# A change to a kernel

A Trainium2 kernel in raw Bass. Each change is traced through the code before it is run; then its result is given, and at the end why.

## The inputs

From the reference program:

~~~python
kernel_name = 'mk_cond_resid_d2_seqx_r8_08b205'
~~~

The reference program's inputs, by name, type and shape:

~~~text
x: float32 [128, 32, 256]
cond_2048: float32 [128, 256]
L0_cond_W_emb: float32 [256, 512]
L0_cond_b_emb: float32 [512]
L0_cond_g_norm: float32 [256]
L0_cond_W_qkv: float32 [256, 768]
L0_cond_g_q: float32 [16]
L0_cond_g_k: float32 [16]
L0_cond_W_out: float32 [256, 256]
L1_cond_W_ih: float32 [256, 768]
L1_cond_W_hh: float32 [256, 768]
L1_cond_b_ih: float32 [768]
L1_cond_b_hh: float32 [768]
~~~

## The kernel

This version passes the check below. Parts that the changes do not touch are left out, as marked.

~~~python
from contextlib import ExitStack
import concourse.bass as bass
from concourse import mybir
F32 = mybir.dt.float32
F32R = mybir.dt.float32r
ALU = mybir.AluOpType
ACT = mybir.ActivationFunctionType
AX_X = mybir.AxisListType.X
P = 128
B, T, D = 128, 32, 256
HEADS, DH = 16, 16
KC = D // P
GB = P // T
NG = B // GB
HC = HEADS // KC
PB = 32
# ... lines 17 to 19 left out
VW = DH + 1
# ... lines 21 to 24 left out
PE_X2T, PE_V, PE_S, PE_PV, PE_QKT, PE_OUT, PE_XT, PE_QK = 11, 4, 7, 8, 5, 10, 2, 3
ACT_LN, ACT_V, ACT_X2T, ACT_QKT, ACT_EXP, ACT_SQX, ACT_SQK, ACT_OT, ACT_XN, ACT_XHAT = 1, 4, 11, 5, 7, 0, 3, 9, 2, 1
DVE_QKN, DVE_SS, DVE_OT, DVE_MAX, DVE_RCP, DVE_XMOD, DVE_RES, DVE_O, DVE_PT = 4, 3, 8, 6, 7, 1, 9, 7, 6
POOL_XN, POOL_KEYS, POOL_OT, POOL_XLO, POOL_NEWTON = 3, 6, 10, 3, 1
# ... lines 29 to 33 left out
FIRST_LOOPED = 12
FIRST_SPREAD = 7
def adaptive_attention_gru(
    nc: bass.Bass, x, cond, w_emb, b_emb, g_norm, w_qkv, g_q, g_k, w_out, w_ih, w_hh, b_ih, b_hh, out,
):
    ctx = ExitStack()
    with ctx:
        def sb(name, shape, dt=F32):
            return ctx.enter_context(nc.sbuf_tensor(name, shape, dt))
        def bank(name):
            return ctx.enter_context(nc.psum_tensor(name, [P, BANK], F32))
        def sem(name):
            return ctx.enter_context(nc.semaphore(name))
        ident = sb("ident", [P, P])
        stage_w = sb("stage_w", [P, KC, 3 * D])
        stage_wo = sb("stage_wo", [P, KC, D])
        w_emb_sb = sb("w_emb_sb", [P, KC, 2 * D])
        w_hh_sb = sb("w_hh_sb", [P, KC, 3 * D])
        wqkv_hi = sb("wqkv_hi", [P, KC, 3 * D], F32R)
        wqkv_lo = sb("wqkv_lo", [P, KC, 3 * D], F32R)
        wo_parts = sb("wo_parts", [P, 2, KC, D], F32R)
        wo_hi, wo_lo = wo_parts[:, 0, :, :], wo_parts[:, 1, :, :]
        pair_hi = wo_parts
        wih_hi = sb("wih_hi", [P, KC, 3 * D], F32R)
        wih_lo = sb("wih_lo", [P, KC, 3 * D], F32R)
        vec_rows = sb("vec_rows", [8, P])
        vec_cols = sb("vec_cols", [P, 8])
# ... lines 61 to 68 stand in the diff
        parity = sb("parity", [P, 2])
        gqk_parity = sb("gqk_parity", [P, 2])
        mod_scale = sb("mod_scale", [P, KC, NG, GB])
        mod_shift = sb("mod_shift", [P, KC, NG, GB])
        condT = sb("condT", [P, KC, B])
        h = sb("h", [P, 4, D])
        hT_hi = sb("hT_hi", [P, KC, B], F32R)
        hT_lo = sb("hT_lo", [P, KC, B], F32R)
        x2_rows = w_emb_sb[:, :, :].rearrange("p c (s d) -> p (c s) d", s=2)
# ... lines 78 to 83 stand in the diff
        xn_hi = sb("xn_hi", [P, 2, D], F32R)
        xn_lo = sb("xn_lo", [P, 2, D], F32R)
        NS = 2 * HEADS + 1
# ... lines 87 to 91 left out
        newton_a = sb("newton_a", [P, 2, NS])
        newton_b = sb("newton_b", [P, 2, NS])
        rs = sb("rs", [P, 2, NS])
# ... lines 95 to 102 stand in the diff
        k_masked = operands[:, KD:KD + KM].rearrange("p (s r f) -> p s r f", s=2, r=2)
        v_rows = sb("v_rows", [P, 2, HEADS, VW])
        v_diag = sb("v_diag", [P, 4, GB, HEADS, VW])
        row_max = sb("row_max", [P, 2, HEADS])
        logits = sb("logits", [P, 2, HEADS * T])
        probsT = sb("probsT", [P, 2, HEADS, T])
# ... lines 109 to 111 left out
        oT_hi = sb("oT_hi", [P, 2, D], F32R)
        oT_lo = sb("oT_lo", [P, 2, D], F32R)
        x2 = sb("x2", [P, 4, D])
        x2T = sb("x2T", [P, KC * T * B])
        pair_lo = sb("pair_lo", [P, 2, KC, 2 * B], F32R)
        taken = [0]
        def gru_tile(*shape):
            n = 1
            for size in shape:
# ... lines 121 to 123 left out
            names = " ".join("abc"[:len(shape)])
            sizes = {k: v for k, v in zip("abc", shape)}
# ... lines 126 to 128 left out
        p_s = ctx.enter_context(nc.psum_tensor("bank3", [P, 2 * BANK], F32))
        p_o = bank("bank5")
        p_qk2 = ctx.enter_context(nc.psum_tensor("bank6", [P, 2 * BANK], F32))
# ... lines 132 to 144 left out
        ih_loaded = sem("ih_loaded")
        hh_loaded = sem("hh_loaded")
# ... lines 147 to 161 left out
        wqk_ready = sem("wqk_ready")
        wv_hi_ready = sem("wv_hi_ready")
        wv_ready = sem("wv_ready")
        wo_sum = sem("wo_sum")
        wo_hi_ready = sem("wo_hi_ready")
        wo_ready = sem("wo_ready")
        wih_hi_ready = sem("wih_hi_ready")
# ... lines 169 to 175 stand in the diff
        threes_ready = sem("threes_ready")
        first_ss = sem("first_ss")
        first_norm = sem("first_norm")
# ... lines 179 to 193 left out
        qkn_ready = sem("qkn_ready")
# ... lines 195 to 205 left out
        logits_ready = sem("logits_ready")
# ... lines 207 to 210 left out
        o_ready = sem("o_ready")
        oT_ready = sem("oT_ready")
        oT_hi_ready = sem("oT_hi_ready")
        oT_lo_ready = sem("oT_lo_ready")
        w_ps = sem("w_ps")
        x2_ready = sem("x2_ready")
# ... lines 217 to 227 left out
        h_ready = [sem(f"h_ready{c}") for c in range(KC)]
        hT_ps = [sem(f"hT_ps{c}") for c in range(KC)]
        hi_ready = [sem(f"hi_ready{c}") for c in range(KC)]
        lo_ready = [sem(f"lo_ready{c}") for c in range(KC)]
        pair_hi_ready = sem("pair_hi_ready")
        pair_lo_ready = sem("pair_lo_ready")
        y_ready = sem("y_ready")
# ... lines 235 to 237 left out
        x2_loaded = [sem(f"x2_loaded{i}") for i in range(4)]
        out_done = [sem(f"out_done{s}") for s in range(4)]
        def group(base, u, lag, count=NG):
            g = base + (u - lag)
            if isinstance(g, int) and not 0 <= g < count:
                return None
            return g
        def later(g, n):
            return not isinstance(g, int) or g >= n
        def spread(g, slot, parts):
            return (g - slot) * (8 * parts) + 16 * parts
        def pipeline(eng, body, last):
            for i in range(FIRST_LOOPED):
                body(i - i % UNROLL, i % UNROLL)
            with eng.Fori(FIRST_LOOPED // UNROLL, NG // UNROLL) as q:
                for u in range(UNROLL):
# ... lines 254 to 261 stand in the diff
            return min(g + n, NG) if isinstance(g, int) else g + n
        def norm_item(base, u, lag):
            n = group(base, u, lag, NG + LAG_QK)
            return None if isinstance(n, int) and n < LAG_QK else n
        def norm_columns(n):
            return 0, (NS - 1 if isinstance(n, int) and not FIRST_NORMED <= n < NG else NS)
        rz_banks = [p.rearrange("p (c f) -> p c f", c=KC)[:, :, 0:2 * P] for p in (p_qk2[:, :], p_s[:, :])]
        n_banks = [p_qkT, p_o]
        hT_banks = [p_xTw[:, 0:P], p_vx2[:, 0:P]]
        def pair_index(base, n):
            return (base // 4) * 2 + n if isinstance(base, int) else turn[0] * 2 + n
        def has_pair(base, n):
            return not isinstance(base, int) or base // 2 + n < T // 2
# ... lines 275 to 277 left out
        def gru_steps(eng, body):
            for s in range(4):
                body(0, s)
            with eng.Fori(1, T // 4 - 1) as q:
# ... lines 282 to 284 left out
            for s in range(4):
                body(T - 4, s)
        block = ctx.enter_context(nc.Block())
        @block.sync
        def _(sp):
            x_groups = x.rearrange("(g b) t d -> (b t) g d", b=GB)
            qkv_chunks = w_qkv.rearrange("(c p) n -> p c n", p=P)
            def load_x(lo, hi, loaded):
                sp.dma_start(x_in[:, lo:hi, 0:D], x_groups[:, lo:hi, :]).then_inc(loaded, 16)
            sp.dma_start(cond_sb[:, :], cond).then_inc(cond_loaded, 16)
            load_x(0, FIRST_PAIR, x_first_loaded)
            for row, vector in ((0, b_emb), (4, g_norm)):
                n = vector.shape[0] // P
                sp.dma_start(vec_rows[row:row + n, :], vector.rearrange("(n p) -> n p", p=P)).then_inc(vec_loaded, 16)
            sp.dma_start(stage_w[:, 1, 0:2 * D], qkv_chunks[:, 1, 0:2 * D]).then_inc(qk_loaded[1], 16)
            for row, gain in ((6, g_q), (7, g_k)):
                sp.dma_start(vec_rows[row:row + 1, :].rearrange("o (h d) -> o h d", d=DH),
                             gain.unsqueeze(0).unsqueeze(0).broadcast_to([1, HC, DH])).then_inc(vec_loaded, 16)
            load_x(FIRST_PAIR, 4, x_loaded[0])
            sp.wait_ge(qk_loaded[0], 16)
            sp.wait_ge(qk_loaded[1], 16)
            sp.dma_start(stage_w[:, :, 2 * D:3 * D], qkv_chunks[:, :, 2 * D:3 * D]).then_inc(wv_loaded, 16)
            load_x(4, 8, x_loaded[1])
# ... lines 308 to 317 stand in the diff
                sp.wait_ge(v_ready, v + 1)
                for b in range(GB):
                    rows = slice(T * b, T * b + T)
                    sp.dma_start(v_diag[rows, place, b, :, :].rearrange("p h f -> p (h f)"),
                                 v_rows[rows, slot, :, :].rearrange("p h f -> p (h f)"))\
                      .then_inc(v_diag_ready[slot], 16)
            def place_keys(g, slot):
                sp.wait_ge(k_masked_ready, g + 1)
                for i, (first, count) in enumerate(KEY_STRIPS):
                    rows = slice(PB * first, PB * (first + count))
                    sp.dma_start(k_diag[rows, slot, i % 2, :, :, :].rearrange("p r j k -> p (r j k)"),
                                 k_masked[rows, slot, :, :].rearrange("p r f -> p (r f)"))\
                      .then_inc(k_diag_ready[slot], 16)
            def body(base, u):
                g = group(base, u, SP_KEYS)
                if g is not None:
                    place_keys(g, (u - SP_KEYS) % 2)
                v = group(base, u, SP_V)
                if v is not None:
# ... lines 337 to 349 stand in the diff
            def load_rows(t, s):
                sp.dma_start(x2_rows[:, s, :], out[:, t, :]).then_inc(x2_loaded[s], 16)
            def store_rows(t, s):
                sp.wait_ge(y_ready, t + 1)
                sp.dma_start(out[:, t, :], x2_rows[:, s, :]).then_inc(out_done[s], 16)
            def rows(q, s):
                store_rows(q * 4 + s, s)
                if later(q, 1) or s >= 2:
                    sp.wait_ge(out_done[(s + 2) % 4], 16 * q + (16 if s >= 2 else 0))
# ... lines 359 to 361 left out
            for s in range(4):
                rows(0, s)
            with sp.Fori(1, T // 4 - 1) as q:
                for s in range(4):
                    rows(q, s)
            for s in range(2):
                rows(T // 4 - 1, s)
            store_rows(T - 2, 2)
            sp.wait_ge(last_y_ready[0], 1)
            sp.dma_start(out[:, T - 1, 0:P], x2_rows[:, 3, 0:P]).then_inc(out_done[3], 16)
            for s, done in enumerate(out_done):
                sp.wait_ge(done, 16 * (T // 4) + (16 if s == 3 else 0))
        @block.gpsimd
        def _(pool):
# ... lines 376 to 379 left out
            pool.memset(x_in[:, :, D:D + 1], (4.0 * RMS_EPS) ** 0.5 / SUM_SCALE_X).then_inc(eps_ready, 1)
# ... lines 381 to 390 left out
            def shift(g, slot):
# ... lines 392 to 396 left out
                pool.tensor_tensor(xn[:, slot, :].rearrange("p (c b t) -> p c b t", c=KC, b=GB),
                                   xmod[:, slot, :].rearrange("p (c b t) -> p c b t", c=KC, b=GB),
                                   mod_shift[:, :, g, :].unsqueeze(3).broadcast_to([P, KC, GB, T]),
                                   ALU.add).then_inc(xn_ready, 1)
# ... lines 401 to 425 left out
            def body(base, u):
# ... lines 427 to 432 left out
                o = group(base, u, POOL_OT)
                if o is not None:
                    attention_low_part(o, (u - POOL_OT) % 2)
                g = group(base, u, POOL_XLO)
                if g is not None:
                    input_low_part(g, (u - POOL_XLO) % 2)
                if turn_is(base, u, POOL_XLO):
                    second_norms()
# ... lines 441 to 460 stand in the diff
            pool.wait_ge(threes_ready, 1)
            pool.wait_ge(ones_ready, 2)
            def second_norms():
# ... lines 464 to 473 left out
            pipeline(pool, body, NG - 1 + POOL_OT)
            pool.wait_ge(x2T_ready, NG)
# ... lines 476 to 483 left out
            def step(base, s):
                t = base + s
                for c in range(KC):
# ... lines 487 to 504 stand in the diff
            act.dma_start(w_emb_sb[:, :, :], w_emb.rearrange("(c p) n -> p c n", p=P)).then_inc(emb_loaded, 16)
            act.dma_start(stage_w[:, 0, 0:2 * D], w_qkv.rearrange("(c p) n -> p c n", p=P)[:, 0, 0:2 * D])\
               .then_inc(qk_loaded[0], 16)
            act.preload_act_table_set("natural_log_exp_and_others")
            act.wait_ge(condT_ps, 1)
            act.copy(condT[:, :, :], p_w.rearrange("p (c b) -> p c b", c=KC)).then_inc(condT_ready, 1)
            def first_squares(lo, hi):
                for n in range(lo, hi):
                    if n >= 1:
                        act.wait_ge(ssx_ready, n)
                    act.activation(square_x[:, :], x_in[:, n, :], ACT.Square, scale=SUM_SCALE_X,
# ... lines 516 to 526 left out
            act.copy(vec_cols[:, :], p_o[:, 0:8]).then_inc(vec_cols_ready, 1)
            def projection_weights(c):
                act.wait_ge(qk_loaded[c], 16)
                act.copy(wqkv_hi[:, c, 0:2 * D], stage_w[:, c, 0:2 * D]).then_inc(wqk_hi_ready, 1)
# ... lines 531 to 536 left out
                act.activation(norm_first[:, 2, second], norm_first[:, 0, second], ACT.Ln).then_inc(ln_ready, LAG_QK)
                act.wait_ge(ln_ready, LAG_QK)
                act.activation(norm_first[:, 3, second], norm_first[:, 2, second], ACT.Exp, scale=-0.5)\
                   .then_inc(rs0_ready, LAG_QK)
# ... lines 541 to 560 stand in the diff
                if hi == NS:
                    act.wait_ge(ssx_ready, n + 1)
                act.activation(ln_ms[:, nslot, lo:hi], ss[:, nslot, lo:hi], ACT.Ln).then_inc(ln_ready, 1)
                act.wait_ge(ln_ready, n + 1)
                act.activation(rs0[:, nslot, lo:hi], ln_ms[:, nslot, lo:hi], ACT.Exp,
                               scale=-0.5).then_inc(rs0_ready, 1)
            def values(v, slot):
# ... lines 568 to 572 left out
                act.copy(v_rows[:, slot, :, 0:DH], p_v.rearrange("p (h d) -> p h d", h=HEADS)).then_inc(v_ready, 1)
            def result(d):
                act.wait_ge(x2T_ps, d + 1)
                act.copy(x2T[:, :].rearrange("p (c t g b) -> p c t g b", c=KC, t=T, b=GB)[:, :, :, d, :],
                         p_x2T.rearrange("p (c b t) -> p c t b", c=KC, b=GB)).then_inc(x2T_ready, 1)
            out_groups = out.rearrange("(g b) t d -> (b t) g d", b=GB)
            def store_results(o, slot):
                act.wait_ge(x2_ready, o + 1)
                groups = out_groups[:, bass.ds(o - 1, 2), :] if not isinstance(o, int) else out_groups[:, o - 1:o + 1, :]
                act.dma_start(groups, x2[:, slot - 1:slot + 1, :]).then_inc(x2_stored[slot // 2], 16)
            def queries_keys(g, slot):
# ... lines 584 to 587 left out
                act.copy(qkT[:, slot, :], p_qkT[:, :]).then_inc(qkT_ready, 1)
            def exponentials(g, slot):
                act.wait_ge(logits_ready, g + 1)
                act.activation(logits[:, slot, :], logits[:, slot, :], ACT.Exp).then_inc(probs_ready, 1)
            def input_squares(n, nslot):
                if isinstance(n, int):
                    if n % 4 == 0:
                        act.wait_ge(x_loaded[n // 4], 16)
                    if n == FIRST_LOOPED - 1:
                        for loaded in x_loaded[FIRST_LOOPED // 4:]:
                            act.wait_ge(loaded, 16)
# ... lines 599 to 615 left out
            def input_high_part(m, slot):
# ... lines 617 to 619 left out
                act.copy(xn_hi[:, slot, :], xn[:, slot, :]).then_inc(xn_hi_ready, 1)
# ... lines 621 to 632 left out
            def body(base, u):
# ... lines 634 to 644 left out
                if turn_is(base, u, NG + ACT_QKT):
# ... lines 646 to 649 left out
                g = group(base, u, ACT_EXP)
                if g is not None:
                    exponentials(g, (u - ACT_EXP) % 2)
# ... lines 653 to 658 left out
                g = group(base, u, ACT_OT)
                if g is not None:
                    attention_high_part(g, (u - ACT_OT) % 2)
# ... lines 662 to 665 left out
                if n is not None and not turn_is(base, u, ACT_XHAT + 1):
                    scaled_input(n, (u - ACT_XHAT) % 2)
                if turn_is(base, u, ACT_XHAT):
# ... lines 669 to 687 stand in the diff
                e = s % 2
                if later(t, 1):
                    for c in range(KC):
# ... lines 691 to 697 stand in the diff
                def update_gate(c):
                    act.activation(z_g[:, c, :], rz_banks[e][:, c, P:2 * P], ACT.Sigmoid).then_inc(z_ready[c], 1)
                def new_gate(c):
# ... lines 701 to 710 left out
            act.dma_start(out[:, T - 1, P:D], x2_rows[:, 3, P:D]).then_inc(out_done[3], 16)
        @block.vector
        def _(dve):
            dve.memset(operands[:, 0:KD], 0.0).then_inc(k_diag_clear, 1)
            dve.wait_ge(ident_ready, 1)
            dve.tensor_reduce(head_rows[:, :], ident[:, :].rearrange("p (h d) -> p h d", d=DH),
                              AX_X, ALU.add).then_inc(parity_step, 1)
            dve.wait_ge(parity_step, 1)
            dve.tensor_reduce(parity[:, :], head_rows[:, :].rearrange("p (n r) -> p r n", r=2),
                              AX_X, ALU.add).then_inc(parity_step, 1)
            dve.wait_ge(threes_ready, 1)
# ... lines 722 to 730 left out
            def modulation():
                dve.wait_ge(vec_cols_ready, 1)
                dve.tensor_scalar(bemb1[:, :], bemb[:, 0:KC], 1.0, None, ALU.add).then_inc(vec_ready, 1)
                dve.wait_ge(emb_ps, 1)
                dve.wait_ge(vec_ready, 1)
                for c in range(KC):
                    last = dve.tensor_scalar(mod_scale[:, c, :, :].rearrange("p g b -> p (g b)"),
                                             p_s[:, c * B:c * B + B], bemb1[:, c:c + 1], gnorm[:, c:c + 1],
                                             ALU.add, ALU.mult)
                last.then_inc(scale_ready, 1)
            def shifts_and_gains():
                for c in range(KC):
                    last = dve.tensor_scalar(mod_shift[:, c, :, :].rearrange("p g b -> p (g b)"),
                                             p_s[:, (KC + c) * B:(KC + c) * B + B], bemb[:, KC + c:KC + c + 1], None,
                                             ALU.add)
                last.then_inc(mod_ready, 1)
# ... lines 747 to 753 left out
            def projection_weights(c):
                dve.wait_ge(wqk_hi_ready, c + 1)
                dve.tensor_tensor(wqkv_lo[:, c, 0:2 * D], stage_w[:, c, 0:2 * D], wqkv_hi[:, c, 0:2 * D].bitcast(F32),
                                  ALU.subtract).then_inc(wqk_ready, 1)
            def value_weights():
                dve.wait_ge(wv_hi_ready, 1)
                dve.tensor_tensor(wqkv_lo[:, :, 2 * D:3 * D], stage_w[:, :, 2 * D:3 * D],
                                  wqkv_hi[:, :, 2 * D:3 * D].bitcast(F32), ALU.subtract).then_inc(wv_ready, 1)
            def output_weights():
                dve.wait_ge(wo_loaded, 16)
                dve.wait_ge(ident_ready, 1)
                for c in range(KC):
                    last = dve.tensor_tensor(stage_wo[:, c, c * P:c * P + P], stage_wo[:, c, c * P:c * P + P],
                                             ident[:, :], ALU.add)
                last.then_inc(wo_sum, 1)
                dve.wait_ge(wo_sum, 1)
                dve.tensor_copy(wo_hi[:, :, :], stage_wo[:, :, :]).then_inc(wo_hi_ready, 1)
# ... lines 771 to 783 stand in the diff
                                  ALU.subtract).then_inc(wih_ready, 1)
            def normalized(g, slot, nslot):
                dve.wait_ge(rs_ready, g + LAG_QK + 1)
                if later(g, 2):
                    dve.wait_ge(qkT_ps, g - 1)
                dve.tensor_tensor(qkn[:, slot, :].rearrange("p (h d) -> p h d", d=DH),
                                  p_qk[slot][:, :].rearrange("p (h d) -> p h d", d=DH),
                                  rs[:, nslot, 0:2 * HEADS].unsqueeze(2).broadcast_to([P, 2 * HEADS, DH]),
                                  ALU.mult).then_inc(qkn_ready, 1)
            def sums_of_squares(g, nslot):
                dve.wait_ge(sq_ready, g + 1)
                dve.tensor_reduce(ss[:, nslot, 0:2 * HEADS], square_qk[:, :, :],
                                  AX_X, ALU.add).then_inc(ssqk_ready, 1)
            def attention_transposed(o, slot):
                dve.wait_ge(o_ready, o + 1)
# ... lines 799 to 805 left out
            def shifted_scores(g, slot):
# ... lines 807 to 809 left out
                dve.tensor_tensor(logits[:, slot, :].rearrange("p (i h k) -> p i h k", i=2, k=T), s_heads,
                                  row_max[:, slot, :].rearrange("p (i h) -> p i h", i=2).unsqueeze(3)
                                  .broadcast_to([P, 2, HEADS // 2, T]),
                                  ALU.subtract).then_inc(logits_ready, 1)
# ... lines 814 to 817 left out
            def attention_output(o, slot):
                dve.wait_ge(inv_ready, o + 1)
                dve.tensor_tensor(o_sb[:, slot, :].rearrange("p (n d) -> p n d", d=DH), o_heads[:, :, 0:DH],
                                  inv_sum[:, slot, :].unsqueeze(2).broadcast_to([P, HEADS, DH]),
                                  ALU.mult).then_inc(o_ready, 1)
# ... lines 823 to 832 left out
            def residual(o, slot):
# ... lines 834 to 837 left out
                dve.tensor_tensor(x2[:, slot, :], p_w, x_in[:, o, 0:D], ALU.add).then_inc(x2_ready, 1)
# ... lines 839 to 844 left out
            def body(base, u):
# ... lines 846 to 862 left out
                if g is not None:
                    modulated(g, (u - DVE_XMOD) % 2)
                o = group(base, u, DVE_RES)
# ... lines 866 to 875 stand in the diff
                g = group(base, u, DVE_PT)
                if g is not None:
                    probs_transposed(g, (u - DVE_PT) % 2)
                if turn_is(base, u, 0):
                    modulation()
                if turn_is(base, u, DVE_XMOD):
                    shifts_and_gains()
                if turn_is(base, u, DVE_XMOD + 1):
                    value_weights()
                if turn_is(base, u, 5):
                    output_weights()
            pipeline(dve, body, NG - 1 + DVE_RES)
# ... lines 888 to 893 stand in the diff
                hn, xn_gate = n_banks[e][:, 0:D], n_banks[e][:, D:2 * D]
                last = isinstance(t, int) and t == T - 1
                def cols(c):
# ... lines 897 to 902 left out
                def new_input(c):
                    dve.wait_ge(rh_ready[c], t + 1)
                    dve.tensor_tensor(npre[:, c, :], xn_gate[:, cols(c)], rh[:, c, :], ALU.add)\
# ... lines 906 to 910 left out
                def new_state(c):
                    dve.wait_ge(zn_ready[c], t + 1)
                    dve.wait_ge(zh_ready[c], t + 1)
                    if c == 0 and later(t, 4):
                        dve.wait_ge(y_ready, t - 3)
                    dve.tensor_tensor(h[:, s, cols(c)], zh[:, c, :], zn[:, c, :], ALU.subtract)\
                       .then_inc(h_ready[c], 1)
                def low_state(c):
                    dve.wait_ge(hi_ready[c], t + 2)
                    dve.tensor_tensor(hT_lo[:, c, :], hT_banks[c], hT_hi[:, c, :].bitcast(F32),
                                      ALU.subtract).then_inc(lo_ready[c], 1)
                def last_output(c):
                    dve.wait_ge(h_ready[c], T)
                    if c == 0:
                        dve.wait_ge(x2_loaded[3], 16 * (T // 4))
                    dve.tensor_tensor(x2_rows[:, 3, cols(c)], h[:, 3, cols(c)], x2_rows[:, 3, cols(c)],
                                      ALU.add).then_inc(last_y_ready[c], 1)
# ... lines 928 to 934 left out
                if last:
                    last_output(0)
                new_state(1)
                if last:
                    last_output(1)
                    return
# ... lines 941 to 947 stand in the diff
            def products(dst, hi, lo, whi, wlo, start=True):
                terms = [(a[c], w[c]) for c in range(KC) for a, w in ((hi, whi), (hi, wlo), (lo, whi))]
                for i, (a, w) in enumerate(terms):
                    last = pe.matmul(dst, a, w, start=start and i == 0, stop=i == len(terms) - 1,
                                     skip_group_check=True)
                return last
            def keep_busy(tile, count):
                for _ in range(count):
# ... lines 956 to 959 left out
            for c in range(KC):
                last = pe.transpose(p_w[:, c * B:c * B + B], cond_sb[:, c * P:c * P + P], ident[:, :])
            last.then_inc(condT_ps, 1)
# ... lines 963 to 965 left out
            for m in range(2 * KC):
                for c in range(KC):
                    last = pe.matmul(p_s[:, m * B:m * B + B], w_emb_sb[:, c, m * P:m * P + P], condT[:, c, :],
                                     start=c == 0, stop=c == KC - 1)
            last.then_inc(emb_ps, 1)
# ... lines 971 to 973 left out
            def projection_input(slot):
                return ([xn_hi[:, slot, c * P:c * P + P] for c in range(KC)],
                        [xn_lo[:, slot, c * P:c * P + P] for c in range(KC)])
            def gate_columns(weights, k, block):
                if block == "n":
                    return weights[:, k, 2 * D:3 * D]
                return weights[:, k, 0:2 * D].rearrange("p (g c a) -> p c g a", g=2, c=KC)[:, block]
            def add_product(dst, moved, weights, k, block):
                if block != "n":
                    dst = dst.rearrange("p (g a) -> p g a", g=2)
                return pe.matmul(dst, moved, gate_columns(weights, k, block), start=False, stop=True,
                                 skip_group_check=True)
            def state_block(e, block):
                return n_banks[e][:, 0:D] if block == "n" else rz_banks[e][:, block, :]
            def input_block(e, block):
                return n_banks[e][:, D:2 * D] if block == "n" else rz_banks[e][:, block, :]
            def state_high(e, block, k):
                add_product(state_block(e, block), hT_hi[:, k, :], wqkv_hi, k, block)
                return add_product(state_block(e, block), hT_hi[:, k, :], wqkv_lo, k, block)
            def state_low(e, block, k):
                return add_product(state_block(e, block), hT_lo[:, k, :], wqkv_hi, k, block)
# ... lines 995 to 1013 stand in the diff
                for i, (x_part, w_part) in enumerate(terms):
                    for signal, count in ready[i]:
                        pe.wait_ge(signal, count)
                    for c in range(KC):
                        last = pe.matmul(p_qk[0][:, :], x_part[:, 0, c * P:c * P + P], w_part[:, c, 0:2 * D],
                                         start=i + c == 0, stop=i + c == len(terms), skip_group_check=True)
                last.then_inc(qk_ps, 1)
            def query_key_products(g, slot):
                if isinstance(g, int) and g == 0:
# ... lines 1023 to 1025 left out
                if later(g, 2):
                    pe.wait_ge(qkn_ready, g - 1)
                hi, lo = projection_input(slot)
                products(p_qk[slot][:, :], hi, lo, [wqkv_hi[:, c, 0:2 * D] for c in range(KC)],
                         [wqkv_lo[:, c, 0:2 * D] for c in range(KC)]).then_inc(qk_ps, 1)
            def value_projection(g, slot):
                if isinstance(g, int) and g == 0:
                    pe.wait_ge(wv_ready, 1)
# ... lines 1034 to 1036 left out
                products(p_v, hi, lo, [wqkv_hi[:, c, 2 * D:3 * D] for c in range(KC)],
                         [wqkv_lo[:, c, 2 * D:3 * D] for c in range(KC)]).then_inc(v_ps, 1)
            def input_transposes(g, slot):
# ... lines 1040 to 1042 left out
                for c in range(KC):
                    last = pe.transpose(p_xT[:, c * P:c * P + P], xhat[:, slot, c * P:c * P + P], ident[:, :])
                last.then_inc(xT_ps, 1)
            def result_transposes(d, slot):
                pe.wait_ge(x2_ready, d + 1)
# ... lines 1048 to 1050 left out
                for c in range(KC):
                    last = pe.transpose(p_x2T[:, c * P:c * P + P], x2[:, slot, c * P:c * P + P], ident[:, :])
                last.then_inc(x2T_ps, 1)
            def query_key_transposes(g, slot):
                pe.wait_ge(qkn_ready, g + 1)
                if later(g, 1):
                    pe.wait_ge(qkT_ready, g)
                for m in range(2 * KC):
                    last = pe.transpose(p_qkT[:, m * P:m * P + P], qkn[:, slot, m * P:m * P + P], ident[:, :])
                last.then_inc(qkT_ps, 1)
            def scores(g, slot):
                pe.wait_ge(k_diag_ready[slot], spread(g, slot, len(KEY_STRIPS)))
                if later(g, 1):
                    pe.wait_ge(logits_ready, g)
                pe.sem_inc(scores_clear, 1)
                for c in range(KC):
                    for b in range(GB):
                        for i in range(2):
                            rows = slice(2 * PB * i, 2 * PB * i + 2 * PB)
                            last = pe.matmul(s_tiles[i][T * b:T * b + T, c * P:c * P + P]
# ... lines 1071 to 1073 left out
                last.then_inc(s_ps, 1)
            def attention_products(g, slot, place):
                pe.wait_ge(probsT_ready, g + 1)
                pe.wait_ge(v_diag_ready[slot], spread(g, slot, GB))
                if later(g, 1):
                    pe.wait_ge(o_ready, g)
                for hq in range(HEADS // 4):
                    for j in range(4):
# ... lines 1082 to 1084 left out
                        dst = p_o[32 * j:32 * j + 32, 0:GB * HEADS // 4 * VW]\
                            .rearrange("p (b n f) -> p b n f", b=GB, f=VW)[:, :, hq, :]
                        last = pe.matmul(dst, probsT[:, slot, column, :], v_diag[:, place, :, head, :],
                                         start=True, stop=True)
                last.then_inc(o_ps, 1)
            def output_projection(g, slot):
                pe.wait_ge(oT_lo_ready, g + 1)
                pe.wait_ge(xmod_ready, capped(g, PE_OUT - PE_XT))
                if isinstance(g, int) and g == 0:
                    pe.wait_ge(wo_ready, 1)
                if later(g, 1):
                    pe.wait_ge(x2_ready, g)
# ... lines 1097 to 1100 left out
            def body(base, u):
                if turn_is(base, u, PE_QK):
# ... lines 1103 to 1115 left out
                g = group(base, u, PE_QKT)
                if g is not None:
                    query_key_transposes(g, (u - PE_QKT) % 2)
                g = group(base, u, PE_OUT)
                if g is not None:
                    output_projection(g, (u - PE_OUT) % 2)
                g = group(base, u, PE_XT)
                if g is not None:
                    input_transposes(g, (u - PE_XT) % 2)
                if turn_is(base, u, PE_QK):
                    keep_busy(p_qk[1], 9)
# ... lines 1127 to 1155 stand in the diff
                for k in range(KC):
                    for term in range(2):
                        input_term(0, 0, block, k, term)
            pe.wait_ge(pair_lo_ready, 1)
            for block, done in zip(blocks, (rz_ps[0], n_ps, rz_ps[1])):
                for k in range(KC):
                    last = input_term(0, 0, block, k, 2)
                last.then_inc(done, 1)
            def step(base, s):
                t = base + s
                e, pair_slot = s % 2, s // 2
                if isinstance(t, int) and t == 0:
                    return
# ... lines 1169 to 1176 stand in the diff
                    input_term(e, pair_slot, block, k, term)
                turned(0)
                for block, k, term in inputs[FIRST_INPUTS:]:
                    input_term(e, pair_slot, block, k, term)
                turned(1)
                pe.wait_ge(hi_ready[0], t + 1)
                state_high(e, 0, 0)
                state_high(e, "n", 0)
                pe.wait_ge(lo_ready[0], t + 1)
                state_low(e, 0, 0)
                state_low(e, "n", 0)
                pe.wait_ge(hi_ready[1], t + 1)
                state_high(e, 0, 1)
                state_high(e, "n", 1)
                pe.wait_ge(lo_ready[1], t + 1)
                state_low(e, 0, 1).then_inc(rz_ps[0], 1)
                state_low(e, "n", 1).then_inc(n_ps, 1)
                for k in range(KC):
                    state_high(e, 1, k)
                    last = state_low(e, 1, k)
                last.then_inc(rz_ps[1], 1)
# ... lines 1198 to 1200 left out
_OUTS = [((B, T, D), 'float32')]
# ... lines 1202 to 1212 left out
    for i, (shape, dtype) in enumerate(_OUTS):
# ... lines 1214 to 1218 left out
~~~

## The check

Each version is built for the chip and then run in the instruction-level simulator with its race detector on. The run must end, and the outputs must be finite and agree with the reference within bounds. A version can fail by a data race, a semaphore race, a deadlock, NaN or inf, wrong values, a read of memory that it has not written, or a refusal by the build. The simulator fills memory that was never written with NaN and refuses most reads of bytes that still belong to an earlier tile.

## Change 1, to the kernel above

~~~diff
--- before.py
+++ after.py
@@ -61,8 +61,6 @@
         bemb = vec_cols[:, 0:4]
         gnorm = vec_cols[:, 4:6]
         gq_col, gk_col = vec_cols[:, 6:7], vec_cols[:, 7:8]
-        bias_row = sb("bias_row", [1, 2, 3 * D])
-        ones_row = sb("ones_row", [1, P])
         bemb1 = sb("bemb1", [P, KC])
         gqk = sb("gqk", [P, 1])
         head_rows = sb("head_rows", [P, P // DH])
@@ -78,6 +76,9 @@
         cond_sb = h[:, 3, :]
         x_in = sb("x_in", [P, NG, D + 1])
         square_x = sb("square_x", [P, D + 1])
+        biases = x_in[:, 0:6, :].rearrange("p g d -> p (g d)")[:, 0:6 * D].rearrange("p (i f) -> p i f", i=2)
+        bias_n = biases[:, :, 2 * D:3 * D]
+        bias_rz = x_in[:, 6:8, :].rearrange("p g d -> p (g d)")[:, 0:2 * D].rearrange("p (c f) -> p c f", c=KC)
         xhat = sb("xhat", [P, 2, D])
         xmod = sb("xmod", [P, 2, D])
         xn = sb("xn", [P, 2, D])
@@ -95,8 +96,6 @@
         norm_first = sb("norm_first", [P, 7, FIRST_NORMED])
         qkn = sb("qkn", [P, 2, 2 * D])
         qkT = sb("qkT", [P, 2, 2 * D])
-        bias_rz = qkn[:, 0, :].rearrange("p (c f) -> p c f", c=KC)
-        bias_n = qkn[:, 1, :]
         KD, KM = 2 * 2 * 2 * D, 2 * 2 * D
         operands = sb("operands", [P, 14 * D])
         k_diag = operands[:, 0:KD].rearrange("p (s n r j k) -> p s n r j k", s=2, n=2, r=2, k=T)
@@ -169,7 +168,8 @@
         wih_ready = sem("wih_ready")
         whh_hi_ready = sem("whh_hi_ready")
         whh_lo_ready = sem("whh_lo_ready")
-        bias_ps = sem("bias_ps")
+        bias_ready = sem("bias_ready")
+        gates_clear = [sem(f"gates_clear{e}") for e in range(2)]
         bias_loaded = sem("bias_loaded")
         rz_set = sem("rz_set")
         n_set = sem("n_set")
@@ -254,8 +254,6 @@
                     body(q * UNROLL, u)
             for i in range(NG, last + 1):
                 body(i - i % UNROLL, i % UNROLL)
-        def capped_set(t):
-            return max(t, 1) if isinstance(t, int) else t
         def turn_is(base, u, number):
             return isinstance(base, int) and base + u == number
         def capped(g, n):
@@ -308,10 +306,6 @@
             sp.dma_start(stage_wo[:, :, :], w_out.rearrange("(c p) n -> p c n", p=P)).then_inc(wo_loaded, 16)
             for i in range(2, FIRST_SPREAD):
                 load_x(4 * i, 4 * i + 4, x_loaded[i])
-            def input_gate_weights():
-                sp.wait_ge(wqk_ready, KC)
-                sp.wait_ge(wv_ready, 1)
-                sp.dma_start(stage_w[:, :, :], w_ih.rearrange("(c p) n -> p c n", p=P)).then_inc(ih_loaded, 16)
             sp.wait_ge(k_diag_clear, 1)
             sp.wait_ge(ones_ready, 2)
             def place_values(v, slot, place):
@@ -337,13 +331,6 @@
                     place_values(v, (u - SP_V) % 2, (u - SP_V) % 4)
                 if turn_is(base, u, SP_V):
                     load_x(4 * FIRST_SPREAD, NG, x_loaded[FIRST_SPREAD])
-                if turn_is(base, u, NG):
-                    input_gate_weights()
-                if turn_is(base, u, NG + 1):
-                    sp.dma_start(w_hh_sb[:, :, :], w_hh.rearrange("(c p) n -> p c n", p=P)).then_inc(hh_loaded, 16)
-                if turn_is(base, u, NG + 2):
-                    for i, vector in enumerate((b_ih, b_hh)):
-                        sp.dma_start(bias_row[:, i, :], vector.unsqueeze(0)).then_inc(bias_loaded, 16)
             pipeline(sp, body, NG - 1 + max(SP_V, SP_KEYS))
             for stored in x2_stored:
                 sp.wait_ge(stored, 16 * (NG // 4))
@@ -441,20 +428,24 @@
                 n = norm_item(base, u, POOL_NEWTON)
                 if n is not None:
                     newton(n, (u - POOL_NEWTON) % 2)
-                if turn_is(base, u, NG - 3 + POOL_OT):
-                    state_weights(0, 0)
-                if turn_is(base, u, NG - 2 + POOL_OT):
-                    state_weights(0, 1)
-                if turn_is(base, u, NG - 1 + POOL_OT):
-                    state_weights(1, 0)
-                    state_weights(1, 1)
+                for i in range(2 * KC):
+                    if turn_is(base, u, NG + POOL_XLO + 3 + i):
+                        state_weights(i // 2, i % 2)
+                if turn_is(base, u, NG + POOL_XLO):
+                    summed_biases()
+            def summed_biases():
+                pool.wait_ge(bias_loaded, 32)
+                for c in range(KC):
+                    last = pool.tensor_tensor(bias_rz[:, c, :].rearrange("p (g a) -> p g a", g=2),
+                                              *(biases[:, i, 0:2 * D].rearrange("p (g c a) -> p c g a", g=2, c=KC)[:, c]
+                                                for i in range(2)), ALU.add)
+                last.then_inc(bias_ready, 1)
             def state_weights(k, half):
                 cols = slice(half * 3 * P, half * 3 * P + 3 * P)
-                pool.wait_ge(whh_hi_ready, 1)
+                pool.wait_ge(whh_hi_ready, k + 1)
                 pool.tensor_tensor(wqkv_lo[:, k, cols], w_hh_sb[:, k, cols], wqkv_hi[:, k, cols].bitcast(F32),
                                    ALU.subtract).then_inc(whh_lo_ready, 1)
             pool.memset(threes[:, :], 3.0).then_inc(threes_ready, 1)
-            pool.memset(ones_row[:, :], 1.0).then_inc(threes_ready, 1)
             pool.memset(square_qk[:, :, DH:DH + 1], 4.0 * RMS_EPS).then_inc(eps_ready, 1)
             pool.memset(v_rows[:, :, :, DH:VW], 1.0).then_inc(ones_ready, 1)
             pool.memset(v_diag[:, :, :, :, :], 0.0).then_inc(ones_ready, 1)
@@ -487,18 +478,18 @@
                     pool.wait_ge(z_ready[c], t + 1)
                     pool.tensor_tensor(zh[:, c, :], z_g[:, c, :], h[:, (s + 3) % 4, c * P:c * P + P],
                                        ALU.mult).then_inc(zh_ready[c], 1)
+                if isinstance(t, int) and t == T - 1:
+                    return
+                pool.wait_ge(h_ready[0], t + 1)
+                pool.wait_ge(h_ready[1], t + 1)
+                pool.wait_ge(x2_loaded[s], 4 * base + 16)
+                pool.tensor_tensor(x2_rows[:, s, :], h[:, s, :], x2_rows[:, s, :], ALU.add).then_inc(y_ready, 1)
                 pair = (s + 3) // 2
                 if s == 0 or has_pair(base, pair):
                     if s % 2 == 0:
                         low_pair(pair_index(base, pair), pair % 2)
                     else:
                         high_pair(pair_index(base, pair), pair % 2)
-                if isinstance(t, int) and t == T - 1:
-                    return
-                pool.wait_ge(h_ready[0], t + 1)
-                pool.wait_ge(h_ready[1], t + 1)
-                pool.wait_ge(x2_loaded[s], 4 * base + 16)
-                pool.tensor_tensor(x2_rows[:, s, :], h[:, s, :], x2_rows[:, s, :], ALU.add).then_inc(y_ready, 1)
             gru_steps(pool, step)
         @block.scalar
         def _(act):
@@ -541,20 +532,29 @@
             def value_weights():
                 act.wait_ge(wv_loaded, 16)
                 act.copy(wqkv_hi[:, :, 2 * D:3 * D], stage_w[:, :, 2 * D:3 * D]).then_inc(wv_hi_ready, 1)
+            def load_gate_weights(i):
+                if i < KC:
+                    act.wait_ge(wqk_ready, KC)
+                    act.wait_ge(wv_ready, 1)
+                source, staged, loaded = ((w_ih, stage_w, ih_loaded), (w_hh, w_hh_sb, hh_loaded))[i // KC]
+                act.dma_start(staged[:, i % KC, :], source[(i % KC) * P:(i % KC) * P + P, :]).then_inc(loaded, 16)
             def gate_weights():
-                act.wait_ge(ih_loaded, 16)
+                act.wait_ge(ih_loaded, 16 * KC)
                 act.copy(wih_hi[:, :, :], stage_w[:, :, :]).then_inc(wih_hi_ready, 1)
-            def state_weights():
-                act.wait_ge(hh_loaded, 16)
+            def state_weights(k):
+                act.wait_ge(hh_loaded, 16 * KC)
                 act.wait_ge(qk_ps, NG)
                 act.wait_ge(v_ps, NG)
-                act.copy(wqkv_hi[:, :, :], w_hh_sb[:, :, :]).then_inc(whh_hi_ready, 1)
+                act.copy(wqkv_hi[:, k, :], w_hh_sb[:, k, :]).then_inc(whh_hi_ready, 1)
+            def load_biases():
+                act.wait_ge(x2_ready, 8)
+                for i, vector in enumerate((b_hh, b_ih)):
+                    act.dma_start(biases[:, i, :], vector.unsqueeze(0).broadcast_to([P, 3 * D])).then_inc(bias_loaded, 16)
             def first_state():
                 for c in range(KC):
                     act.copy(hT_hi[:, c, :], condT[:, c, :]).then_inc(hi_ready[c], 1)
-            def kept_bias():
-                act.wait_ge(bias_ps, 1)
-                act.copy(bias_rz[:, :, :], rz_banks[0]).then_inc(rz_set, 1)
+            def set_gates(e):
+                act.copy(rz_banks[e], bias_rz[:, :, :]).then_inc(rz_set, 1)
             def roots(n, nslot):
                 lo, hi = norm_columns(n)
                 act.wait_ge(ssqk_ready, n - LAG_QK + 1)
@@ -669,19 +669,29 @@
                     scaled_input(1, 1)
                     projection_weights(1)
                     second_norms()
+                for i in range(2 * KC):
+                    if turn_is(base, u, FIRST_LOOPED - 2 * KC + i):
+                        load_gate_weights(i)
                 if turn_is(base, u, ACT_XN):
                     value_weights()
-                if turn_is(base, u, NG - 1 + ACT_EXP):
-                    state_weights()
-                if turn_is(base, u, NG - 1 + ACT_OT):
+                if turn_is(base, u, NG):
+                    load_biases()
+                for k in range(KC):
+                    if turn_is(base, u, NG + ACT_V + k):
+                        state_weights(k)
+                if turn_is(base, u, NG - 2 + ACT_OT):
                     first_state()
-                    kept_bias()
+                    act.wait_ge(bias_ready, 1)
+                    act.wait_ge(gates_clear[0], 1)
+                    set_gates(0)
             pipeline(act, body, NG - 1 + ACT_X2T)
             act.wait_ge(x2T_ready, NG)
             def split_pair(u, slot):
                 act.copy(pair_hi[:, slot, :, :], x2T_pair(u)).then_inc(pair_hi_ready, 1)
             split_pair(0, 0)
             act.preload_act_table(ACT.Sigmoid)
+            act.wait_ge(gates_clear[1], 1)
+            set_gates(1)
             split_pair(1, 1)
             def step(base, s):
                 t = base + s
@@ -691,7 +701,7 @@
                         act.wait_ge(hT_ps[c], t)
                         act.copy(hT_hi[:, c, :], hT_banks[c]).then_inc(hi_ready[c], 1)
                     if not (isinstance(t, int) and t == T - 1):
-                        act.copy(rz_banks[1 - e], bias_rz[:, :, :]).then_inc(rz_set, 1)
+                        set_gates(1 - e)
                 def reset_gate(c):
                     act.wait_ge(rz_ps[c], t + 1)
                     act.activation(r_g[:, c, :], rz_banks[e][:, c, 0:P], ACT.Sigmoid).then_inc(r_ready[c], 1)
@@ -771,13 +781,16 @@
                 dve.wait_ge(wo_hi_ready, 1)
                 dve.tensor_tensor(wo_lo[:, :, :], stage_wo[:, :, :], wo_hi[:, :, :].bitcast(F32),
                                   ALU.subtract).then_inc(wo_ready, 1)
+            def set_new_gate(e):
+                dve.tensor_copy(n_banks[e].rearrange("p (i f) -> p i f", i=2), bias_n).then_inc(n_set, 1)
             def first_state():
-                dve.wait_ge(bias_ps, 1)
-                dve.tensor_copy(bias_n[:, :], n_banks[0][:, :]).then_inc(n_set, 1)
                 for c in range(KC):
                     dve.wait_ge(hi_ready[c], 1)
                     dve.tensor_tensor(hT_lo[:, c, :], condT[:, c, :], hT_hi[:, c, :].bitcast(F32),
                                       ALU.subtract).then_inc(lo_ready[c], 1)
+                dve.wait_ge(bias_loaded, 32)
+                dve.wait_ge(gates_clear[0], 1)
+                set_new_gate(0)
             def gate_weights(c):
                 dve.wait_ge(wih_hi_ready, 1)
                 dve.tensor_tensor(wih_lo[:, c, :], stage_w[:, c, :], wih_hi[:, c, :].bitcast(F32),
@@ -866,10 +879,10 @@
                 if o is not None:
                     residual(o, (u - DVE_RES) % 4)
                 if turn_is(base, u, NG - 2 + DVE_RES):
+                    first_state()
                     gate_weights(0)
                 if turn_is(base, u, NG - 1 + DVE_RES):
                     gate_weights(1)
-                    first_state()
                 o = group(base, u, DVE_O)
                 if o is not None:
                     attention_output(o, (u - DVE_O) % 2)
@@ -888,6 +901,8 @@
             dve.wait_ge(pair_hi_ready, 1)
             dve.tensor_tensor(pair_lo[:, 0, :, :], x2T_pair(0), pair_hi[:, 0, :, :].bitcast(F32),
                               ALU.subtract).then_inc(pair_lo_ready, 1)
+            dve.wait_ge(gates_clear[1], 1)
+            set_new_gate(1)
             def step(base, s):
                 t = base + s
                 e = s % 2
@@ -941,7 +956,7 @@
                 for c in range(KC):
                     low_state(c)
                 if not (isinstance(t, int) and t + 2 >= T):
-                    dve.tensor_copy(n_banks[e][:, :], bias_n[:, :]).then_inc(n_set, 1)
+                    set_new_gate(e)
             gru_steps(dve, step)
         @block.tensor
         def _(pe):
@@ -995,19 +1010,14 @@
             def input_term(e, pair_slot, block, k, term):
                 part, weights = ((pair_hi, wih_hi), (pair_hi, wih_lo), (pair_lo, wih_hi))[term]
                 return add_product(input_block(e, block), part[:, pair_slot, k, e * B:e * B + B], weights, k, block)
-            def set_biases(e):
-                pe.wait_ge(bias_loaded, 32)
-                pe.wait_ge(threes_ready, 2)
-                rows = [bias_row[:, i, 0:2 * D].rearrange("p (g c a) -> p c g a", g=2, c=KC) for i in range(2)]
-                for c in range(KC):
-                    for i in range(2):
-                        pe.matmul(rz_banks[e][:, c, :].rearrange("p (g a) -> p g a", g=2), ones_row[:, :], rows[i][:, c],
-                                  start=i == 0, stop=i == 1, skip_group_check=True)
-            def set_new_biases(e):
-                pe.matmul(n_banks[e][:, 0:D], ones_row[:, :], bias_row[:, 1, 2 * D:3 * D], start=True, stop=True,
-                          skip_group_check=True)
-                return pe.matmul(n_banks[e][:, D:2 * D], ones_row[:, :], bias_row[:, 0, 2 * D:3 * D], start=False,
-                                 stop=True, skip_group_check=True)
+            def unread_products(tiles, count):
+                for i in range(count):
+                    dst = tiles[i % len(tiles)]
+                    last = pe.matmul(dst, oT_hi[:, 1, 0:P], wo_parts[:, 0, :, :].rearrange("p c f -> p (c f)")[:, 0:dst.shape[1]],
+                                     start=True, stop=True)
+                return last
+            def clear_gates(e):
+                return unread_products([rz_banks[e][:, 0, :], rz_banks[e][:, 1, :], n_banks[e][:, :]], 3)
             def first_query_key_products():
                 terms = [(xn_hi, wqkv_hi), (xn_hi, wqkv_lo), (xn_lo, wqkv_hi)]
                 ready = [((xn_hi_ready, 1), (wqk_hi_ready, KC)), ((wqk_ready, KC),), ((xn_lo_ready, 1),)]
@@ -1127,29 +1137,37 @@
                 g = group(base, u, PE_QK)
                 if g is not None:
                     query_key_products(g, (u - PE_QK) % 2)
+                if turn_is(base, u, NG - 1 + PE_QKT):
+                    pe.wait_ge(qkn_ready, NG - 1)
+                    unread_products([rz_banks[0][:, 0, :]], 6)
                 if turn_is(base, u, NG + PE_QKT):
                     pe.wait_ge(qkn_ready, NG)
+                    unread_products([rz_banks[0][:, 0, :], rz_banks[0][:, 1, :]], 6)
+                if turn_is(base, u, NG + 1 + PE_QKT):
                     pe.wait_ge(qkT_ready, NG)
-                    set_biases(0)
-                    set_new_biases(0).then_inc(bias_ps, 1)
-                if turn_is(base, u, NG - 1 + PE_OUT):
-                    pe.wait_ge(logits_ready, NG)
-                    pe.wait_ge(o_ready, NG)
-                    set_biases(1)
-                    set_new_biases(1)
+                    unread_products([rz_banks[0][:, 0, :], rz_banks[0][:, 1, :]], 3)
+                    clear_gates(0).then_inc(gates_clear[0], 1)
+                if turn_is(base, u, NG + 3 + PE_QKT):
+                    pe.wait_ge(rz_set, 1)
+                    pe.wait_ge(n_set, 1)
+                    for k in range(KC):
+                        pe.wait_ge(lo_ready[k], 1)
+                        for block in blocks:
+                            state_low(0, block, k)
+                if turn_is(base, u, NG + 4 + PE_QKT):
+                    state_high_terms(wqkv_hi)
+            blocks = (0, "n", 1)
+            def state_high_terms(weights):
+                for k in range(KC):
+                    for block in blocks:
+                        add_product(state_block(0, block), hT_hi[:, k, :], weights, k, block)
             pipeline(pe, body, NG - 1 + PE_X2T)
-            blocks = (0, "n", 1)
-            pe.wait_ge(rz_set, 1)
-            pe.wait_ge(n_set, 1)
-            for k in range(KC):
-                pe.wait_ge(hi_ready[k], 1)
-                pe.wait_ge(lo_ready[k], 1)
-                for block in blocks:
-                    state_low(0, block, k)
             pe.wait_ge(whh_lo_ready, 4)
-            for k in range(KC):
-                for block in blocks:
-                    state_high(0, block, k)
+            state_high_terms(wqkv_lo)
+            pe.wait_ge(logits_ready, NG)
+            pe.wait_ge(o_ready, NG)
+            unread_products([rz_banks[1][:, 0, :], rz_banks[1][:, 1, :]], 5)
+            clear_gates(1).then_inc(gates_clear[1], 1)
             pe.wait_ge(pair_hi_ready, 1)
             pe.wait_ge(wih_ready, KC)
             for block in blocks:
@@ -1169,8 +1187,8 @@
                 def turned(c):
                     pe.wait_ge(h_ready[c], t)
                     pe.transpose(hT_banks[c], h[:, (s + 3) % 4, c * P:c * P + P], ident[:, :]).then_inc(hT_ps[c], 1)
-                pe.wait_ge(rz_set, capped_set(t))
-                pe.wait_ge(n_set, capped_set(t))
+                pe.wait_ge(rz_set, t + 1)
+                pe.wait_ge(n_set, t + 1)
                 pe.wait_ge(pair_lo_ready, pair_index(base, pair_slot) + 1)
                 inputs = [(block, k, term) for block in blocks for k in range(KC) for term in range(3)]
                 for block, k, term in inputs[:FIRST_INPUTS]:
~~~

### Trace

1. Hunks in order.
- `bias_row` and `ones_row` go. `biases`, `bias_n` and `bias_rz` become views of `x_in`; `bias_rz`/`bias_n` leave `qkn`.
- Semaphores: `bias_ps` goes; `bias_ready` and `gates_clear[0..1]` come. `capped_set` goes.
- SP loses the loads of `w_ih`, `w_hh` and the bias vectors. ACT gains them (`load_gate_weights`, `load_biases`).
- Pool: `summed_biases` is new, `state_weights` is timed anew per chunk, the `ones_row` memset goes, and the y add moves ahead of the pair split.
- ACT: `state_weights(k)`, `set_gates(e)`, and waits on `gates_clear`.
- DVE: `set_new_gate(e)`; `first_state` moves to turn NG-2+DVE_RES.
- PE: bias matmuls go. `unread_products` and `clear_gates` come, reading `oT_hi[:, 1, 0:P]` and `wo_parts[:, 0]` and writing `rz_banks`/`n_banks`. State terms move into the pipeline. Steps wait `t + 1` on `rz_set` and `n_set`.

2. Sizes of the views. GB = 4, NG = 32, D = 256. `x_in[:, 0:6, :]` holds 6·257 = 1542 floats against 1536 needed; `x_in[:, 6:8, :]` holds 514 against 512. `bias_n` is [P, 2, 256], with i=0 from `b_hh` and i=1 from `b_ih`. `state_block` "n" is columns 0:D and `input_block` is D:2D, so the order fits.

3. Are groups 0 to 7 of `x_in` free when overwritten? The last printed reader is `residual(o)`, which increments `x2_ready`. `load_biases` has `act.wait_ge(x2_ready, 8)`, so residuals 0..7 are complete. `summed_biases` writes groups 6 and 7 after `bias_loaded` reaches 32, which is later still. Both bias DMAs share that semaphore, but 32 is the full total of the two, so no partial count passes.

4. Counts. `rz_set`: `set_gates(0)` gives 1 and `set_gates(1)` gives 2; ACT step 1 refills bank 0 for step 2, giving 3. PE step 1 waits 2, step 2 waits 3. `n_set`: 2 up front, DVE step 0 gives 3, PE step 2 waits 3. The last PE step, t = 31, waits 32: ACT sets 2 + 30 (steps 1..30) = 32; DVE sets 2 + 30 (steps 0..29) = 32. Both counts are reached.

5. Does writing the gates from ACT/DVE let later matmuls add? The Trainium skill states that engine writes leave `has_written` alone and that a matmul write sets the bits of its columns. `clear_gates` writes 256 columns of each rz bank and all 512 of the n bank with `start=True`, so the bits stand; `add_product` uses `start=False`. The seed is then added to, not overwritten.

6. Are the target banks free for the dummy products? Turn 36 targets `rz_banks[0][:, 0]`, the first half of `p_qk2`; it waits `qkn_ready` 31, so slot 0's last user, group 30, has been normalised. Turn 37 waits 32 for both halves. Turn 38 waits `qkT_ready` 32 before touching `p_qkT`. For e=1, `logits_ready` and `o_ready` at NG cover `p_s` and `p_o`. The destinations hold.

7. Deadlock around turn 39? ACT at 39 waits `bias_ready` (Pool turn 35) and `gates_clear[0]` (PE turn 38). PE turn 40 does `output_projection(30)` before it waits `rz_set`/`n_set`, so DVE's `residual(30)` at turn 39 can finish and reach `set_new_gate(0)`. Pool's `state_weights` from turn 38 waits `whh_hi_ready`, given by ACT at 36 and 37. No cycle shows in the printed lines.

8. Sources of the dummy products, first `wo_parts[:, 0]`. The declarations say `pair_hi = wo_parts`. So `pair_hi[:, 0, :, :]` is exactly those 512 columns. ACT, after its pipeline, runs `act.wait_ge(x2T_ready, NG)` and then `split_pair(0, 0)`, which does `act.copy(pair_hi[:, slot, :, :], ...)` with slot 0.

9. What does PE do then? After its pipeline it runs `pe.wait_ge(whh_lo_ready, 4)`, `state_high_terms(wqkv_lo)`, the waits on `logits_ready` and `o_ready`, then `unread_products([...], 5)` and `clear_gates(1)`: eight matmuls reading `wo_parts[:, 0]`. Only after these comes `pe.wait_ge(pair_hi_ready, 1)`.

10. Does anything hold ACT's copy until those reads end? `x2T_ready` 32 needs `result(31)`, fed by PE's `result_transposes(31)` inside the pipeline, before the dummy products. `gates_clear[1]` is waited on by ACT only after `split_pair(0, 0)` and `preload_act_table`. So the copy is not behind the reads. Nor are the reads behind the copy: `whh_lo_ready`, `logits_ready` and `o_ready` all come from earlier work. The Trainium skill describes the engines as independent streams joined only by semaphores, so this read and write of the same SBUF bytes are unordered. Old code had no such late read: after the pipeline PE read only state weights, then waited `pair_hi_ready`.

11. Are they close in time? PE has six `wqkv_lo` products and eight dummy products after the last X2T; ACT has one copy of x2T and then the split. The windows very probably meet.

12. Second source, `oT_hi[:, 1, 0:P]`. At PE turn 36 `output_projection(26)` has waited `oT_lo_ready` 27 only. Group 27 also uses slot 1; its ACT high part is at ACT turn 36 and depends on products issued at PE turn 35. No wait in PE turn 36 names group 27's `oT`, and the dummy product increments nothing there. The same holds for group 29 at PE turn 38. The body of `attention_high_part` is left out, but the printed waits of PE show no order either; this is a further likely race.

13. Other places. `load_gate_weights` overwrites `stage_w` only after `wqk_ready` 2 and `wv_ready` 1, whose producers follow the ACT copies. The dropped `hi_ready` waits are implied by `lo_ready`. `blocks` and `summed_biases` are bound before `pipeline` calls the bodies.

14. Weighing: counts, banks, seeding and liveness hold. The dummy products discard their values, so the numbers would survive, but their SBUF reads of `wo_parts[:, 0]` meet the unordered write through `pair_hi`, with `oT_hi` slot 1 as a second and earlier case. The forecast is that the race detector stops this version.

Verdict before the run: it fails with a data race (chance of passing: 12 in 100).

### Result

The version failed with a data race.

~~~text
RaceCondition: Single-core race (core 0)
WRITE(oT_hi) without proper synchronization with prior op READ(oT_hi) which is PE instruction #1787, but this WRITE is only synchronized with PE instructions through #1775.
Prior Instruction I-3882 :  PE Matmult out=[dt.float32@bank6_set:[[1024, 128], [1, 256]]] in=[dt.float32r@wo_parts_set:[[1024, 128], [1, 256]], dt.float32r@oT_hi_set+256:[[512, 128], [1, 128]]] start_tensor_calc=True stop_tensor_calc=True tile_size=(128, 128) tile_position=(0, 0) 
Current Instruction I-1575 : ACT TensorCopy wait:S[w_ps]>=26 out=[dt.float32r@oT_hi_set+256:[[512, 128], [32, 4], [128, 2], [1, 32]]] in=[dt.float32@oT_set+256:[[512, 128], [1, 256]]]  update:S[oT_hi_ready]++1
~~~

## Trying a fix

Step 12 found this: PE #1787 is turn 36's dummy read of `oT_hi` slot 1; the ACT write, waiting `w_ps` 26, is synchronized only through #1775. Both sources, including step 8's `wo_parts`, need bytes never rewritten: `ident` covers every call without new waits.

~~~diff
--- before.py
+++ after.py
@@ -1014,5 +1014,6 @@
                 for i in range(count):
                     dst = tiles[i % len(tiles)]
-                    last = pe.matmul(dst, oT_hi[:, 1, 0:P], wo_parts[:, 0, :, :].rearrange("p c f -> p (c f)")[:, 0:dst.shape[1]],
+                    last = pe.matmul(dst.rearrange("p (n f) -> p n f", f=P), ident[:, :],
+                                     ident[:, :].unsqueeze(1).broadcast_to([P, dst.shape[1] // P, P]),
                                      start=True, stop=True)
                 return last
~~~

`ident` is already read by PE's first transposes and stays in use through the last step, so no write can meet the dummy reads. One matmul still covers all 256 or 512 columns, so the bits stand. The new risks are the repeated moving operand and fp32 in place of fp32r; a further fault in left-out lines may also have been hidden. A pass is likely. Chance of passing: 80 in 100.

The patched version passed the check.

The race detector reports no unordered access in the patched version, which was not run on a chip. The patch cures the fault: the dummy products no longer read `oT_hi` or `wo_parts`, and no wait is added. It gives up the fp32r operands for fp32 ones with a repeated moving operand. The words "need bytes never rewritten" are too strict: making each later writer wait on a semaphore raised after the added reads would order the accesses too. The `wo_parts` half was not tested alone. That no later write meets `ident` rests partly on left-out lines.

## Why change 1 failed

The deciding rule comes from the check's race detector, and from the Trainium skill's overview, by which engines run in parallel and are joined only by semaphores: a write must be ordered after every earlier read of the same bytes, even a read whose product is discarded.

Before the change, likely only `output_projection` read `oT_hi` on PE, and `w_ps` covered that read. The dummy products increment nothing at that turn.

A chip would likely be unharmed (not run). The read leaves the copy's bytes alone, and `set_gates`/`set_new_gate` overwrite the products' results.

The trace in hindsight. Step 12 decided it, though steps 8 to 11 and 14 put `wo_parts` first and step 14 called `oT_hi` "a second and earlier case". The `wo_parts` race was not reported; it follows from the printed lines, and the patched version lacks it.

False: step 10, "PE read only state weights"; the old lines after the pipeline also read `hT_lo` through `state_low` and `hT_hi` through `state_high`. The conclusion survives, since neither is `wo_parts`.

Also false in part: step 12, "The same holds for group 29 at PE turn 38". There the last dummy product does increment `gates_clear[0]`. ACT waits on it only at turn 39, after its high part for group 29 at turn 38, so it gives that copy no order.

Step 12 rested on the left-out body of `attention_high_part`; the printed `w_ps` wait of 26 settles that doubt. The pass shows that step 7's order and step 4's counts hold in the simulator.

To carry over. When filler matmuls are added whose results are discarded, check their operand reads too: find the next writer of each operand's slot and whether the count it waits for can be reached only once the added read is done. Here `w_ps` is incremented again after the read, but the count of 26 is reached before it.
